# Re-ordering of the shared routing bank (logits, rank, slot inversion) between TensorE and VectorE, with the hand-over from attention to the expert weights

A Trainium2 kernel in raw Bass, reviewed for correctness before it was run.

## The reference

~~~python
import numpy as np
import jax
import jax.numpy as jnp
def _softmax(x, axis=-1):
    return jax.nn.softmax(x, axis=axis)
def _gelu(x):
    return jax.nn.gelu(x, approximate=True)
def _silu(x):
    return jax.nn.silu(x)
def _sigmoid(x):
    return jax.nn.sigmoid(x)
def _layernorm(x, axis=-1, eps=1e-05):
    m = jnp.mean(x, axis=axis, keepdims=True)
    v = jnp.var(x, axis=axis, keepdims=True)
    return (x - m) / jnp.sqrt(v + eps)
def _scatter_add(tgt, idx, src, axis=0):
    return tgt.at[idx].add(src)
def _segment_sum(src, seg, n):
    return jax.ops.segment_sum(src, seg, n)
kernel_name = 'mk_xattn_ffn_d1_seqx_r2_d04bd8'
def setup_inputs(seed: int=0):
    np.random.seed(seed)
    _w = jnp.asarray
    def _rec_inputs():
        import jax
        import jax.numpy as jnp
        _rk = jax.random.key(seed)
        x = 7.22e-05 + 1 * jax.random.normal(jax.random.fold_in(_rk, 1), (4, 2048, 512), jnp.float32)
        _lenS = 2048 - jax.random.randint(jax.random.fold_in(_rk, 7), (4,), 0, max(1, 2048 // 4) + 1, jnp.int32)
        _lenS2 = 77 - jax.random.randint(jax.random.fold_in(_rk, 8), (4,), 0, max(1, 77 // 4) + 1, jnp.int32)
        _ctx_768P = jax.random.normal(jax.random.fold_in(_rk, 11), (4, 16, 384), jnp.float32)
        _ctx_768c = jax.random.dirichlet(jax.random.fold_in(_rk, 511), 0.3 * jnp.ones((16,), jnp.float32), (4, 77))
        _ctx_768t = jnp.einsum('bsk,bkd->bsd', _ctx_768c, _ctx_768P)
        _ctx_768t = _ctx_768t * jax.lax.rsqrt(jnp.mean(jnp.square(_ctx_768t)) + 1e-12) * 0.953939
        ctx_768 = -0.000191848 + 0.999787 * (_ctx_768t + 0.3 * jax.random.normal(jax.random.fold_in(_rk, 611), (4, 77, 384), jnp.float32))
        return (x, ctx_768)
    x, ctx_768 = _rec_inputs()
    def _L0_xattn_setup():
        import jax, jax.numpy as jnp
        import numpy as np
        NUM_HEADS = 16
        CLAMP = 10000.0
        key = jax.random.key(seed)
        ks = jax.random.split(key, 8)
        B, Nq, Nkv, Cq, Ckv = (4, 1024, 1024, 512, 384)
        s_q = 1.0 / np.sqrt(Cq)
        s_kv = 1.0 / np.sqrt(Ckv)
        return {'query': jax.random.normal(ks[0], (B, Nq, Cq), jnp.float32), 'key_value': jax.random.normal(ks[1], (B, Nkv, Ckv), jnp.float32), 'Wq': jax.random.normal(ks[2], (Cq, Cq), jnp.float32) * s_q, 'bq': jnp.zeros((Cq,), jnp.float32), 'Wk': jax.random.normal(ks[3], (Ckv, Cq), jnp.float32) * s_kv, 'bk': jnp.zeros((Cq,), jnp.float32), 'Wv': jax.random.normal(ks[4], (Ckv, Cq), jnp.float32) * s_kv, 'bv': jnp.zeros((Cq,), jnp.float32), 'Wo': jax.random.normal(ks[5], (Cq, Cq), jnp.float32) * s_q, 'bo': jnp.zeros((Cq,), jnp.float32)}
    _L0_xattn_all = _L0_xattn_setup()
    _L0_xattn_in = {k: v for k, v in _L0_xattn_all.items() if k in ('Wq', 'bq', 'Wk', 'bk', 'Wv', 'bv', 'Wo', 'bo')}
    del _L0_xattn_all
    def _L0_ffn_setup():
        import jax, jax.numpy as jnp
        import numpy as np
        import math
        B, S, H = (8, 2048, 512)
        E, I, K = (8, 1024, 2)
        CAP_FACTOR = 1.0
        def _router(x, expert_embeddings):
            dot = jnp.einsum('bsh,eh->bse', x, expert_embeddings)
            n = dot.shape[0] * dot.shape[1]
            dot2 = dot.reshape(n, E)
            vals, idx = jax.lax.top_k(dot2, K)
            rows = jnp.arange(n)[:, None]
            masked = jnp.full_like(dot2, -jnp.inf).at[rows, idx].set(vals)
            return jax.nn.softmax(masked, axis=-1)
        key = jax.random.key(seed)
        k1, k2, k3, k4 = jax.random.split(key, 4)
        def kaiming(k, shape):
            bound = math.sqrt(3.0 / shape[-1])
            return jax.random.uniform(k, shape, jnp.float32, -bound, bound)
        x = jax.random.normal(k1, (B, S, H), jnp.float32)
        expert_embeddings = kaiming(k2, (E, H))
        first_linear = kaiming(k3, (E, I, H))
        second_linear = kaiming(k4, (E, H, I))
        return {'x': x, 'expert_embeddings': expert_embeddings, 'first_linear': first_linear, 'second_linear': second_linear}
    _L0_ffn_all = _L0_ffn_setup()
    _L0_ffn_in = {k: v for k, v in _L0_ffn_all.items() if k in ('expert_embeddings', 'first_linear', 'second_linear')}
    del _L0_ffn_all
    return {'x': x, 'ctx_768': ctx_768, 'L0_xattn_Wq': _L0_xattn_in['Wq'], 'L0_xattn_bq': _L0_xattn_in['bq'], 'L0_xattn_Wk': _L0_xattn_in['Wk'], 'L0_xattn_bk': _L0_xattn_in['bk'], 'L0_xattn_Wv': _L0_xattn_in['Wv'], 'L0_xattn_bv': _L0_xattn_in['bv'], 'L0_xattn_Wo': _L0_xattn_in['Wo'], 'L0_xattn_bo': _L0_xattn_in['bo'], 'L0_ffn_expert_embeddings': _L0_ffn_in['expert_embeddings'], 'L0_ffn_first_linear': _L0_ffn_in['first_linear'], 'L0_ffn_second_linear': _L0_ffn_in['second_linear']}
def reference(x, ctx_768, L0_xattn_Wq, L0_xattn_bq, L0_xattn_Wk, L0_xattn_bk, L0_xattn_Wv, L0_xattn_bv, L0_xattn_Wo, L0_xattn_bo, L0_ffn_expert_embeddings, L0_ffn_first_linear, L0_ffn_second_linear):
    import jax
    import jax.numpy as jnp
    def _L0_xattn_ref(query, key_value, Wq, bq, Wk, bk, Wv, bv, Wo, bo):
        import jax, jax.numpy as jnp
        import numpy as np
        NUM_HEADS = 16
        CLAMP = 10000.0
        B, Nq, Cq = query.shape
        Nkv = key_value.shape[1]
        H = NUM_HEADS
        D = Cq // H
        scale = D ** (-0.5)
        q = (query @ Wq + bq).reshape(B, Nq, H, D).transpose(0, 2, 1, 3)
        k = (key_value @ Wk + bk).reshape(B, Nkv, H, D).transpose(0, 2, 1, 3)
        v = (key_value @ Wv + bv).reshape(B, Nkv, H, D).transpose(0, 2, 1, 3)
        attn = jnp.einsum('bhqd,bhkd->bhqk', q, k) * scale
        attn = jnp.clip(attn, -CLAMP, CLAMP)
        attn = jax.nn.softmax(attn, axis=-1)
        attn = jnp.where(jnp.any(jnp.isnan(attn)), jnp.asarray(1.0 / Nkv, attn.dtype), attn)
        x = jnp.einsum('bhqk,bhkd->bqhd', attn, v).reshape(B, Nq, Cq)
        return x @ Wo + bo
    def _L0_ffn_ref(x, expert_embeddings, first_linear, second_linear):
        import jax, jax.numpy as jnp
        import numpy as np
        import math
        B, S, H = (8, 2048, 512)
        E, I, K = (8, 1024, 2)
        CAP_FACTOR = 1.0
        def _router(x, expert_embeddings):
            dot = jnp.einsum('bsh,eh->bse', x, expert_embeddings)
            n = dot.shape[0] * dot.shape[1]
            dot2 = dot.reshape(n, E)
            vals, idx = jax.lax.top_k(dot2, K)
            rows = jnp.arange(n)[:, None]
            masked = jnp.full_like(dot2, -jnp.inf).at[rows, idx].set(vals)
            return jax.nn.softmax(masked, axis=-1)
        batch, seq, hidden = x.shape
        n_tokens = batch * seq
        expert_capacity = math.ceil(n_tokens / E * CAP_FACTOR)
        weights = _router(x, expert_embeddings)
        ones = (weights > 0).astype(weights.dtype)
        cap_ones = jnp.where(jnp.cumsum(ones, axis=0) <= expert_capacity, ones, 0.0)
        caw = weights * cap_ones
        vals, idx = jax.lax.top_k(caw.T, expert_capacity)
        index = idx.reshape(-1)
        x_flat = x.reshape(n_tokens, hidden)
        tokens = x_flat[index].reshape(E, expert_capacity, hidden)
        inter = jax.nn.relu(jnp.einsum('ech,eih->eci', tokens, first_linear))
        out = jnp.einsum('eci,ehi->ech', inter, second_linear)
        out = out * vals[:, :, None]
        final = jnp.zeros((n_tokens, hidden), x.dtype).at[index].add(out.reshape(-1, hidden))
        return final.reshape(x.shape)
    x = x + _L0_xattn_ref(_layernorm(x, axis=-1), ctx_768, L0_xattn_Wq, L0_xattn_bq, L0_xattn_Wk, L0_xattn_bk, L0_xattn_Wv, L0_xattn_bv, L0_xattn_Wo, L0_xattn_bo)
    x = x + _L0_ffn_ref(_layernorm(x, axis=-1), L0_ffn_expert_embeddings, L0_ffn_first_linear, L0_ffn_second_linear)
    return x
_drawn_inputs = setup_inputs
def setup_inputs(seed=0):
    import zlib
    import numpy as np
    out = dict(_drawn_inputs(seed))
    spreads = {'L0_xattn_bq': (0.0, 0.1),
     'L0_xattn_bk': (0.0, 0.1),
     'L0_xattn_bv': (0.0, 0.1),
     'L0_xattn_bo': (0.0, 0.1)}
    factors = {}
    for name, (base, spread) in spreads.items():
        noise = np.random.default_rng([zlib.crc32(name.encode()), seed]).standard_normal(out[name].shape)
        drawn = base * np.exp(spread * noise) if base else spread * noise
        out[name] = jnp.asarray(drawn.astype(out[name].dtype))
    for name, factor in factors.items():
        out[name] = (out[name] * factor).astype(out[name].dtype)
    return out
~~~

## The kernel before

This version failed with a data race:

~~~text
PsumBankConflict: PSUM bank conflict (core 0): DVE READ(ps) and the earlier PE WRITE(ps) both use PSUM bank 7, partitions 0-31, and nothing orders them: the earlier instruction is PE instruction #5172 and engine DVE is only synchronized with PE instructions through #5168. Two engines may not access one 2048-byte PSUM bank within the same 32-partition quadrant at the same time, reads included and whether or not their bytes overlap (here partitions 0-127 on PE and 0-127 on DVE): the bank is one single-ported RAM per partition and the hardware does not arbitrate. On trn2 the NEFF runs to completion and NRT reports TRAINIUM_NC_ERROR_TYPE_PSUM_COLLISION (NRT_EXEC_COMPLETED_WITH_ERR, code 1004), a colliding read can return corrupted data and a colliding Activation or DVE write is mostly dropped; measured for every pairing of a PE write, an Activation read or write and a DVE read or write in one block, clean across quadrants and across banks. Order the two with a semaphore wait, or put them on different banks. (neuron-cc's scheduler fences such pairs, in a pass concourse does not run; Tile serializes the accesses to each PSUM bank.)
Prior Instruction I-11693 :  PE Matmult out=[dt.float32@ps_set+3840:[[4096, 128], [1, 64]]] in=[dt.float16@put_124_set+448:[[512, 128], [1, 64]], dt.float16@pick_122_set+896:[[1024, 128], [1, 128]]] start_tensor_calc=False stop_tensor_calc=True tile_size=(128, 128) tile_position=(0, 0)  update:S[inv]++1
[cut]
~~~

Parts that the change does not touch are left out, as marked.

~~~python
from contextlib import ExitStack
import numpy as np
import concourse.bass as bass
from concourse import mybir
F32 = mybir.dt.float32
F16 = mybir.dt.float16
BF16 = mybir.dt.bfloat16
I32 = mybir.dt.int32
U32 = mybir.dt.uint32
ALU = mybir.AluOpType
ACT = mybir.ActivationFunctionType
AX_X = mybir.AxisListType.X
RMAX = bass.bass_isa.ReduceOp.max
P = 128
SLAB = 212832
B, SEQ, D = 4, 2048, 512
N = B * SEQ
T = N // P
TG = 2
NG = T // TG
GW = TG * P
TPB = SEQ // P
CK, NKV, HEADS = 384, 77, 16
GK = 4 * NKV
KALL = HEADS * NKV
NCH = (KALL + P - 1) // P
E, I, CAP = 8, 1024, 1024
EPS = 1e-5
CLAMP = 10000.0
DH = 32
PSC = 1024.0
XT = 3
RT = 5
SDB = 3
XO = 5
XR = 528
XB = [2, 2, 4, 8, 16, 16, 16]
RG = [16, 16, 16, 12, 4]
RMAXN = 16
PAIRS = [(g, c) for g in range(4) for c in range(GK * g // P, (GK * (g + 1) - 1) // P + 1)]
PASSES = ((0, 0), (1, 0), (0, 1))
LOADS = "l_k l_wq l_v l_wo l_em l_b3 l_w1 l_w2"
FROM_PE = "early tx q s pv o t2 lg pos inv w1p gT f1 f2"
FROM_ACT = ("kvf n1 hi kb0 xTh qf low e rs phi of x1T bend pick ex w1hi w2hi xn xhi hhi")
FROM_DVE = ("v zero amax scale fact bor lo kb1 own embc lns lna seed1 normv raw mx "
            "cl sm r xTl x1 l2s l2a seed2 lgc dd mask pm sx gd put pickv acc up idx w1x w2x w1y w1s w2s w1lo w2lo "
            "xlo hlo y gt gs")
FROM_POOL = "made vz allmax chain normp qlo olo pz pn plo n2p w1r w2r"
# ... lines 49 to 66 left out
def xattn_moe(nc, x, ctxT, wq, bq, wk, bk, wv, bv, wo, bo, embT, w1T, w2T, out, xrow):
    ctx = ExitStack()
    with ctx:
        slab = ctx.enter_context(nc.sbuf_tensor("slab", [P, SLAB], mybir.dt.uint8))
# ... lines 71 to 201 left out
        ps = ctx.enter_context(nc.psum_tensor("ps", [P, 8, 512], F32))
# ... lines 203 to 210 left out
        S = {n: ctx.enter_context(nc.semaphore(n))
# ... lines 212 to 223 left out
        VB = 16 * len(pieces)
# ... lines 225 to 254 left out
        def attention_done(eng):
# ... lines 256 to 260 left out
            eng.wait_ge(S["o"], T)
            eng.wait_ge(S["lg"], T)
            eng.wait_ge(S["ex"], len(RG))
            eng.wait_ge(S["pn"], T)
# ... lines 265 to 270 left out
        def sync(sp):
# ... lines 272 to 294 left out
            def store_s(R):
                t0, t1 = r_span[R]
                sp.wait_ge(S["gd"], R + 1)
                sp.dma_start(xrow.rearrange("(t p) c -> p t c", p=P)[:, t0:t1, D:XR],
                             stt[:, R % 2, 0:t1 - t0, :]).then_inc(S[f"st_s{R % 2}"], 16)
            def p_T(t):
                if not 0 <= t < T:
# ... lines 302 to 308 left out
            def values_place(b, k):
# ... lines 310 to 312 left out
                if k == 0:
                    sp.wait_ge(S["vz"], b + 1)
                    sp.wait_ge(S["lo"], 4)
                sp.dma_start(vb[lo - P * c:hi - P * c, b, :, n, (h % 4) * DH:(h % 4) * DH + DH],
                             vsh[lo - NKV * h:hi - NKV * h, :, b, DH * head_at(h):DH * (head_at(h) + 1)]
                             ).then_inc(S[f"vb{b}"], 16)
            def load_w(e, m):
                st, w, n = (stage1, w1T, 4) if m == 1 else (stage2, w2T, 8)
                if e:
                    sp.wait_ge(S[f"w{m}lo"], 4 * e)
                elif m == 1:
                    sp.wait_ge(S["pv"], 2 * ((B - 1) * TPB // TG))
# ... lines 325 to 416 left out
        def gpsimd(pool):
            chain = Count(S["chain"])
            def norm_pool(b):
                t0, t1 = x_batch[b]
                n = t1 - t0
                y, v, h, mean = rs1[:, t0:t1], nw[:, 0, 0:n], nw[:, 1, 0:n], mv1[:, t0:t1, 0]
                pool.wait_ge(S["seed1"], b - 2)
                chain.up(pool.tensor_scalar(mean, mean, -1.0, None, ALU.mult))
# ... lines 425 to 464 left out
            def p_norm(t):
                if not 0 <= t < T:
                    return
                if t < 2:
                    pool.wait_ge(S["kb0"], 4)
                    pool.wait_ge(S["kb1"], 4)
                    pool.wait_ge(S["lo"], 4)
                    pool.memset(ph[:, t, :, KALL:NCH * P], 0.0).then_inc(S["pz"], 1)
                pool.wait_ge(S["rs"], t + 1)
# ... lines 474 to 487 left out
            def gather_x(e, s):
                if e and s == 0:
                    pool.wait_ge(S["gt"], e)
                if e:
# ... lines 492 to 494 left out
            def gather_o(e, s):
                if s == 0 and e:
                    for z in range(4):
                        pool.wait_ge(S[f"sc{z}"], 32 * e)
# ... lines 499 to 578 left out
        def scalar(act):
# ... lines 580 to 591 left out
            def values_place(k):
                n, c, h, lo, hi = pieces[k]
                act.dma_start(vb[lo - P * c:hi - P * c, 0, :, n, (h % 4) * DH:(h % 4) * DH + DH],
                              vsh[lo - NKV * h:hi - NKV * h, :, 0, DH * head_at(h):DH * (head_at(h) + 1)]
                              ).then_inc(S["vb0"], 16)
            def ln1_apply(t):
# ... lines 598 to 608 left out
            def tx_hi(t):
                if not 0 <= t < T:
                    return
                G, j = divmod(t, TG)
                if G >= 2 and j == 0:
                    act.wait_ge(S["q"], 4 * (G - 1))
                act.wait_ge(S["tx"], t + 1)
                act.copy(xnT[:, G % 2, 0:4, j * P:(j + 1) * P],
                         bT[:, :].rearrange("p (k n) -> p k n", k=4)).then_inc(S["xTh"], 1)
            def q_hi(G, g):
# ... lines 619 to 622 left out
                if n == 0:
                    act.wait_ge(S["fact"], 1)
                if G >= 2 and g == 0:
                    act.wait_ge(S["s"], TG * (G - 1))
                act.wait_ge(S["q"], n + 1)
# ... lines 628 to 655 left out
            def o_hi(G, half):
# ... lines 657 to 659 left out
                if n == 0:
                    act.wait_ge(S["lo"], 3)
                if G >= 2 and half == 0:
                    act.wait_ge(S["o"], TG * (G - 1))
                act.wait_ge(S["pv"], n + 1)
# ... lines 665 to 668 left out
            def t2_copy(t):
                if not 0 <= t < T:
                    return
                if t:
                    act.wait_ge(S["lg"], t)
                act.wait_ge(S["t2"], t + 1)
                act.copy(x1T[:, :, :].rearrange("p k n -> p (k n)"), bT[:, :]).then_inc(S["x1T"], 1)
            def second_exp(R):
                n = RG[R]
                act.wait_ge(S["dd"], R + 1)
                act.activation(ex[:, 0:n], dd[:, 0:n], ACT.Exp).then_inc(S["ex"], 1)
            def onehot(G):
                t0 = TG * G
                R = span_of[t0]
                j0 = t0 - r_span[R][0]
                act.wait_ge(S["sx"], R + 1)
                if G >= 2:
# ... lines 686 to 726 left out
            def h_hi(e, n, part=None):
                half, ic = divmod(n, 8)
                f = f1_count(e, n, part)
                first, count = (4 * half, 4) if part is None else (4 * half + 2 * part, 2)
                if e and n == 0:
                    act.wait_ge(S["f2"], 8 * e)
                act.wait_ge(S["f1"], f)
# ... lines 734 to 764 left out
            act.wait_ge(S["scale"], 4)
            act.wait_ge(S["lo"], 2)
            act.activation(flat3(vsh[0:NKV, 0]), flat3(vf[0:NKV, :, :]), ACT.Copy, scale=sv[0:NKV]
                           ).then_inc(S["hi"], 1)
            for G in range(-5, NG):
# ... lines 770 to 780 left out
                if G == -4:
                    act.wait_ge(S["vz"], 1)
                    act.wait_ge(S["lo"], 4)
                    for k in range(1, len(pieces), 2):
                        values_place(k)
# ... lines 786 to 788 left out
                if G in (9, 17, 25):
                    second_exp((G - 9) // 8)
                o_hi(G + 1, 0)
                tx_hi(2 * G + 13)
                ln1_apply(2 * G + 15)
                steps(ones, 1)
                s_min(2 * G + 8)
                q_hi(G + 5, 2)
                q_hi(G + 5, 3)
                p_hi(2 * G + 7)
                t2_copy(2 * G + 1)
                s_exp(2 * G + 8)
                steps(ones, 1)
                o_hi(G + 1, 1)
                tx_hi(2 * G + 14)
                r_scale(2 * G + 8)
                steps(ones, 99)
                q_hi(G + 6, 0)
                q_hi(G + 6, 1)
            act.wait_ge(S["lo"], 2)
            act.wait_ge(S["lo"], 4)
            for b in range(B):
                act.wait_ge(S[f"vb{b}"], VB)
            for k in range(4):
                w_hi(0, 1, k)
            second_exp(3)
            for H in range(24, 30):
                steps(onehot(H), 4)
            second_exp(4)
            for s in range(3):
                norm_row(0, s)
                if s:
                    act.wait_ge(S["xn"], s)
                    turn_first(s - 1)
            attention_done(act)
            for n in range(8):
                if n == 0:
                    h_hi(0, 0, 0)
                    turn_first(2)
                    norm_row(0, 3)
                elif n % 2:
                    h_hi(0, n, 0)
                    turn_first(3 + n // 2)
                else:
# ... lines 833 to 836 left out
            for e in range(E):
                for n in range(16):
                    h_hi(e, n, 1 if e == 0 and n < 8 else None)
                    if n in (5, 7, 9, 11):
                        w_hi(e, 2, (n - 5) // 2)
# ... lines 842 to 846 left out
        def tensor(pe):
            free = {"T": None, "A0": None, "A1": None, "M": None}
            def keys_mm(g):
                if g == 0:
# ... lines 851 to 867 left out
            def tx(t):
                if not 0 <= t < T:
                    return
                if free["T"]:
                    pe.wait_ge(*free["T"])
                pe.wait_ge(S["n1"], t + 1)
                for k in range(4):
                    ins = pe.transpose(bT[:, k * P:(k + 1) * P], xnf[:, t % 2, k * P:(k + 1) * P], identf[:, :])
                ins.then_inc(S["tx"], 1)
                free["T"] = S["xTl"], t + 1
            def t2(t):
                if not 0 <= t < T:
                    return
                if free["T"]:
                    pe.wait_ge(*free["T"])
                pe.wait_ge(S["x1"], t + 1)
                for k in range(4):
                    ins = pe.transpose(bT[:, k * P:(k + 1) * P], x1[:, t % XO, k * P:(k + 1) * P], identf[:, :])
                ins.then_inc(S["t2"], 1)
                free["T"] = S["x1T"], t + 1
            def q_mm(G, g):
                if not 0 <= G < NG:
                    return
                n = (0, 1, 1, 0)[g]
                if G == 0 and g == 0:
                    pe.wait_ge(S["lo"], 2)
                if g == 0:
                    pe.wait_ge(S["xTl"], TG * G + TG)
                if free[f"A{n}"]:
                    pe.wait_ge(*free[f"A{n}"])
                for k in range(4):
                    for i, (a, b) in enumerate(PASSES):
                        ins = pe.matmul(bA[n][:, 0:GW], wqh[:, b, k, g * P:(g + 1) * P], xnT[:, G % 2, 4 * a + k, :],
                                        start=(k == 0 and i == 0), stop=(k == 3 and i == 2))
                ins.then_inc(S["q"], 1)
                free[f"A{n}"] = S["qf"], 4 * G + g + 1
            def s_mm(t):
                if not 0 <= t < T:
# ... lines 906 to 925 left out
            def pv_mm(G, half):
# ... lines 927 to 929 left out
                if half == 0:
                    pe.wait_ge(S["pT0"], 16 * (G + 1))
                    pe.wait_ge(S["pT1"], 16 * (G + 1))
                    if G % (TPB // TG) == 0:
                        pe.wait_ge(S[f"vb{b}"], VB)
                if free[f"A{half}"]:
                    pe.wait_ge(*free[f"A{half}"])
                for g in (2 * half, 2 * half + 1):
                    cols = slice(GW * (g % 2), GW * (g % 2 + 1))
# ... lines 939 to 944 left out
                    for i, (j, c, a, d) in enumerate(todo):
                        k = PAIRS.index((g, c))
                        K = min(P, KALL - c * P)
# ... lines 948 to 950 left out
                ins.then_inc(S["pv"], 1)
                free[f"A{half}"] = S["of"], 2 * G + half + 1
            def o_mm(t):
                if not 0 <= t < T:
                    return
                G, j = divmod(t, TG)
                if t == 0:
                    pe.wait_ge(S["l_b3"], 48)
                    pe.wait_ge(S["lo"], 3)
                if free[f"A{j}"]:
                    pe.wait_ge(*free[f"A{j}"])
                pe.matmul(bA[j][:, :], onesb[0:3, :], bo3[0:3, :], start=True, stop=False)
                for g in range(4):
                    if j == 0 and g % 2 == 0:
                        pe.wait_ge(S["olo"], 2 * G + g // 2 + 1)
                    for i, (a, b) in enumerate(((0, 0), (0, 1), (1, 0))):
                        ins = pe.matmul(bA[j][:, :], oT[:, G % 2, a, g, j * P:(j + 1) * P], woh[:, b, g, :],
                                        start=False, stop=(g == 3 and i == 2))
                ins.then_inc(S["o"], 1)
                free[f"A{j}"] = S["x1"], t + 1
            def logits(t):
                if not 0 <= t < T:
                    return
                R = span_of[t]
                j = t - r_span[R][0]
                if t == 0:
                    pe.wait_ge(S["embc"], 2)
                if j == 0 and R:
                    pe.wait_ge(S["lgc"], R)
                if free["M"]:
                    pe.wait_ge(*free["M"])
                    free["M"] = None
                pe.wait_ge(S["x1T"], t + 1)
                for k in range(4):
                    ins = pe.matmul(bM[:, E * j:E * (j + 1)], x1T[:, k, :], embc[:, k, :], start=(k == 0),
                                    stop=(k == 3))
                ins.then_inc(S["lg"], 1)
            def rank(R):
                n = RG[R]
                pos = bM[:, 128:128 + n * E].rearrange("p (j e) -> p j e", j=n)
                pe.wait_ge(S["mask"], R + 1)
                if R:
                    pe.wait_ge(S["pm"], R)
                if free["M"]:
                    pe.wait_ge(*free["M"])
                pe.matmul(pos, trih[:, :], mask[:, 0:n, :], start=True, stop=False)
                for j in range(n - 1):
                    pe.matmul(pos[:, j + 1:, :], onesh[:, :],
                              mask[:, j:j + 1, :].to_broadcast([P, n - 1 - j, E]), start=False, stop=False)
                pe.matmul(pos, onesh[:, :], cumh[:, :].unsqueeze(1).to_broadcast([P, n, E]), start=False,
                          stop=True).then_inc(S["pos"], 1)
                free["M"] = S["pm"], R + 1
            def invert(G):
                late = span_of[TG * G] == len(RG) - 1
                if late:
                    pe.wait_ge(S["pickv"], G - 29)
                else:
                    pe.wait_ge(S["pick"], TG * G + TG)
                pe.wait_ge(S["put"], G + 1)
                if free["M"]:
                    pe.wait_ge(*free["M"])
                for i, (j, k) in enumerate([(j, k) for j in range(TG) for k in range(2)]):
                    ins = pe.matmul(bM[:, 256:320], pick[:, G % 2, j, k, :], put[:, G % 2, j, k, :], start=(i == 0),
                                    stop=(i == 2 * TG - 1))
                ins.then_inc(S["inv"], 1)
                free["M"] = S["acc"], G + 1
            def turn_first(s):
                z = (s + 1) % 4
# ... lines 1019 to 1030 left out
            def ffn1(e, n, part=None):
# ... lines 1032 to 1035 left out
                cols, wide = slice(first * P, (first + count) * P), count * P
                if n == 0 and part != 1:
                    pe.wait_ge(S["w1lo"], 4 * (e + 1))
                if f > 4:
# ... lines 1040 to 1050 left out
                for k in range(4):
                    for i, (a, b) in enumerate(((0, 0), (0, 1), (1, 0))):
                        ins = pe.matmul(hb[z][:, 0:wide], w1s[e % 2][:, a, k, ic * P:(ic + 1) * P],
                                        xT[:, 4 * b + k, cols], start=(k == 0 and i == 0), stop=(k == 3 and i == 2))
                ins.then_inc(S["f1"], 1)
            def ffn2(e, s):
# ... lines 1057 to 1059 left out
                if s == 0 or s == 4:
                    pe.wait_ge(S["hlo"], f1_count(e, 7 if s < 4 else 15, 1 if e == 0 and s < 4 else None))
                if e or s >= 4:
                    pe.wait_ge(S["y"], 8 * e + s - 3)
                for k in range(8):
                    for i, (a, b) in enumerate(((0, 0), (0, 1), (1, 0))):
                        ins = pe.matmul(yb[z][:, :], hT[:, a, k, s * P:(s + 1) * P], w2s[e % 2][:, b, k, :],
                                        start=(k == 0 and i == 0), stop=(k == 7 and i == 2))
                ins.then_inc(S["f2"], 1)
            for g in range(4):
                keys_mm(g)
            pe.wait_ge(S["made"], 5)
            pe.matmul(bM[:, 0:P], onesh[:, :], trih[:, :], start=True, stop=True)
            pe.matmul(bM[:, P:P + TPB], trih[:, :], onesh[:, 0:TPB], start=True, stop=True).then_inc(S["early"], 1)
            values_mm(0)
            values_mm(1)
# ... lines 1076 to 1082 left out
            for k in range(4):
                ins = pe.matmul(bM[:, 0:E], onesf[:, :], embs[:, k, :], start=(k == 0), stop=(k == 3))
            ins.then_inc(S["early"], 1)
            tx(2)
            q_mm(0, 0)
            q_mm(0, 1)
            for G in range(-5, NG):
                if G in (11, 19, 27):
                    rank((G - 11) // 8)
                for H in ones_in(G - 1)[:-1]:
                    invert(H)
                o_mm(2 * G)
                o_mm(2 * G + 1)
                for H in ones_in(G - 1)[-1:]:
                    invert(H)
                t2(2 * G)
                s_mm(2 * G + 8)
                pv_mm(G + 1, 0)
                tx(2 * G + 13)
                logits(2 * G)
                q_mm(G + 5, 2)
                q_mm(G + 5, 3)
                t2(2 * G + 1)
                pv_mm(G + 1, 1)
                tx(2 * G + 14)
                logits(2 * G + 1)
                s_mm(2 * G + 9)
                q_mm(G + 6, 0)
                q_mm(G + 6, 1)
            pe.wait_ge(S["w1x"], 1)
            pe.wait_ge(*free["T"])
            pe.transpose(bT[0:1, 0:P], scr[:, 4:5], identf[:, :]).then_inc(S["w1p"], 1)
            pe.wait_ge(S["w1y"], 1)
            pe.matmul(bT[:, 0:1], xs[0:1, 0, 0:P], scr[0:1, 14:15], start=True, stop=True).then_inc(S["w1p"], 1)
            for H in (22, 23):
                invert(H)
            rank(3)
            for H in range(24, 28):
                invert(H)
            rank(4)
            for H in range(28, NG):
                invert(H)
            turn_first(0)
            turn_first(1)
            for n in range(8):
                ffn1(0, n, 0)
                if n == 0:
                    turn_first(2)
                elif n % 2:
                    turn_first(3 + n // 2)
            turn_first(7)
            for e in range(E):
                for n in range(16):
                    ffn1(e, n, 1 if e == 0 and n < 8 else None)
                for s in range(8):
                    ffn2(e, s)
        def vector(dve):
# ... lines 1140 to 1164 left out
            def norm1(b):
                t0, t1 = x_batch[b]
                n = t1 - t0
                vv, h, y, mean = nw[:, 0, 0:n], nw[:, 1, 0:n], rs1[:, t0:t1], mv1[:, t0:t1, 0]
                if b >= 4:
                    dve.wait_ge(S["normp"], b - 3)
                dve.wait_ge(S["lna"], t1)
                then(dve.tensor_scalar(vv, mv1[:, t0:t1, 1], EPS, None, ALU.add))
                yield
                dve.wait_ge(S["v"], v.n)
# ... lines 1175 to 1212 left out
            def numbers():
                dve.wait_ge(S["early"], 5)
                dve.tensor_scalar(iota[:, :], bM[:, 0:P], -1.0, None, ALU.add)
                dve.tensor_scalar(own[:, :], bM[:, P:P + TPB], -1.0, SEQ + 1.0, ALU.mult,
                                  ALU.add).then_inc(S["own"], 1)
                yield
# ... lines 1219 to 1279 left out
            def s_sub(t, half):
                if t >= SDB and half == 0:
                    dve.wait_ge(S["plo"], t - SDB + 1)
                dve.wait_ge(S["mx"], 2 * t + half + 1)
# ... lines 1284 to 1321 left out
                dve.wait_ge(S["o"], t + 1)
                dve.scalar_tensor_tensor(x1[:, slot, :], bA[t % TG][:, :], co, xr[:, t % RT, :], ALU.mult,
                                         ALU.add).then_inc(S["x1"], 1)
            def ln2_stats(t):
                if not 0 <= t < T:
                    return
                dve.wait_ge(S["x1"], t + 1)
                dve.bn_stats(st6b[:, t % 4, :], x1[:, t % XO, :]).then_inc(S["l2s"], 1)
            def ln2_aggr(t):
                if not 0 <= t < T:
                    return
                dve.wait_ge(S["l2s"], t + 1)
                dve.bn_aggr(mv2[:, t, :], st6b[:, t % 4, :]).then_inc(S["l2a"], 1)
            def routing(R):
                t0, t1 = r_span[R]
                n = t1 - t0
                vv, y, h, o = nw2[:, 0, 0:n], nw2[:, 1, 0:n], nw2[:, 2, 0:n], stt[:, R % 2, 0:n, 0]
                two = lambda a: a[:, 0:n, :].rearrange("p j k -> p (j k)")
                if R >= 2:
                    dve.wait_ge(S[f"st_s{R % 2}"], 16 * (R // 2))
                if R == 0:
                    dve.wait_ge(S["made"], 5)
                dve.wait_ge(S["l2a"], t1)
                then(dve.tensor_scalar(vv, mv2[:, t0:t1, 1], EPS, None, ALU.add))
                yield
                dve.wait_ge(S["v"], v.n)
                then(dve.tensor_scalar(y.bitcast(I32), vv.bitcast(I32), 1, None, ALU.arith_shift_right))
                yield
                dve.wait_ge(S["v"], v.n)
                ins = dve.tensor_scalar(y.bitcast(I32), y.bitcast(I32), -1.0, float(0x5F3759DF), ALU.mult, ALU.add)
                if in_dve[R]:
                    then(ins)
                    yield
                    yield from newton(vv, y, h, o)
                else:
                    ins.then_inc(S["seed2"], 1)
                    yield
                dve.wait_ge(S["lg"], t1)
                dve.tensor_copy(lg[:, 0:n, :], bM[:, 0:n * E].rearrange("p (j e) -> p j e", j=n)
                                ).then_inc(S["lgc"], 1)
                yield
                dve.wait_ge(S["lgc"], R + 1)
                for j in range(n):
                    k = then(dve.max(m8[:, j, :], lg[:, j, :]))
                    if j % 4 == 3:
                        yield
                dve.wait_ge(S["v"], k)
                for j in range(n):
                    k = then(dve.max_index(ix[:, j, :], m8[:, j, :], lg[:, j, :]))
                    if j % 4 == 3:
                        yield
                k = then(dve.tensor_tensor(dd[:, 0:n], m8[:, 0:n, 1], m8[:, 0:n, 0], ALU.subtract))
                yield
                if not in_dve[R]:
                    dve.wait_ge(S["n2p"], R + 1)
                dve.wait_ge(S["v"], k)
                dve.tensor_tensor(dd[:, 0:n], dd[:, 0:n], stt[:, R % 2, 0:n, 0], ALU.mult).then_inc(S["dd"], 1)
                then(dve.scalar_tensor_tensor(stt[:, R % 2, 0:n, 1], mv2[:, t0:t1, 0], -1.0, stt[:, R % 2, 0:n, 0],
                                              ALU.mult, ALU.mult))
                yield
# ... lines 1382 to 1389 left out
            def choice(R):
# ... lines 1391 to 1408 left out
                k = then(dve.reciprocal(gw[:, 0:n, 0], den[:, 0:n]))
                yield
                dve.wait_ge(S["v"], k)
                k = then(dve.tensor_tensor(gw[:, 0:n, 1], gw[:, 0:n, 0], ex[:, 0:n], ALU.mult))
                yield
                dve.wait_ge(S["v"], k)
                k = then(dve.tensor_tensor(flat(own_pm), flat(oh[:, 0:n]), gates2, ALU.mult))
                yield
                dve.wait_ge(S["v"], k)
                dve.tensor_tensor(stt[:, R % 2, 0:n, 2:2 + E], own_pm[:, :, 0, :], own_pm[:, :, 1, :],
                                  ALU.add).then_inc(S["gd"], 1)
                yield
                dve.wait_ge(S["mask"], R + 1)
                k = then(dve.tensor_reduce(cumr[:, :], mask[:, 0:n, :].rearrange("p j e -> p e j"), AX_X, ALU.add))
                yield
            def ranking(R):
                n = RG[R]
                pos = bM[:, 128:128 + n * E].rearrange("p (j e) -> p j e", j=n)
                dve.wait_ge(S["gd"], R + 1)
                dve.wait_ge(S["pos"], R + 1)
                then(dve.tensor_tensor(cumh[:, :], cumh[:, :], cumr[:, :], ALU.add))
                dve.tensor_tensor(pm[:, 0:n, 0, :], oh[:, 0:n, 0, :], pos, ALU.mult)
                dve.tensor_tensor(pm[:, 0:n, 1, :], oh[:, 0:n, 1, :], pos, ALU.mult).then_inc(S["pm"], 1)
                yield
                dve.wait_ge(S["pm"], R + 1)
                k = then(dve.tensor_reduce(pk[:, 0:n, :], pm[:, 0:n, :, :], AX_X, ALU.add))
                yield
                dve.wait_ge(S["v"], k)
                k = then(dve.tensor_scalar(pi[:, 0:n, :], pk[:, 0:n, :], -1.0, None, ALU.add))
                yield
                dve.wait_ge(S["v"], k)
                then(dve.tensor_scalar(hc[:, 1, 0:n, :], pi[:, 0:n, :], 7, None, ALU.bitwise_and))
                then(dve.tensor_scalar(hc[:, 0, 0:n, :], pi[:, 0:n, :], 3, None, ALU.arith_shift_right))
                yield
                if R >= 2:
                    dve.wait_ge(S["pick"], r_span[R - 2][1])
                dve.wait_ge(S["v"], v.n)
                k = then(dve.tensor_copy(hcf[:, 0:n, :], hc[:, 1, 0:n, :]))
# ... lines 1447 to 1452 left out
            def value(G):
                R = span_of[TG * G]
                j0 = TG * G - r_span[R][0]
                col = colf[:, R % 2, j0:j0 + TG, :].rearrange("p j k -> p (j k)")
                if G >= 2:
# ... lines 1458 to 1462 left out
            def late_onehot(G):
                t0 = TG * G
                R = span_of[t0]
                j0 = t0 - r_span[R][0]
                for j in range(TG):
                    row = rowf[:, R % 2, j0 + j, :]
# ... lines 1469 to 1472 left out
            def add_slots(G):
                b = G * TG // TPB
                if G and G % (TPB // TG) == 0:
                    dve.wait_ge(S["up"], b)
                dve.wait_ge(S["inv"], G + 1)
                dve.tensor_tensor(acc[:, :], bM[:, 256:320], acc[:, :], ALU.add).then_inc(S["acc"], 1)
            def next_batch(G):
                if (G + 1) * TG % TPB == 0 and G < NG - 1:
                    dve.wait_ge(S["acc"], G + 1)
                    k = then(dve.tensor_scalar(top[:, :], acc[:, :], 0.0, float(SEQ), ALU.is_gt, ALU.mult))
# ... lines 1483 to 1505 left out
            def weight_scale(e, m):
                n = w_scale(e, m)
                first = e == 0 and m == 1
                r, mm = bT[:, 0:1] if first else scr[:, 10 + n:11 + n], scr[:, 20 + n:21 + n]
                if first:
# ... lines 1511 to 1519 left out
            def w_lo(e, m, k):
                n = w_scale(e, m)
                st = stage1 if m == 1 else stage2
                hi, lo = w_parts(e, m, k)
                dve.wait_ge(S[f"w{m}hi"], 4 * e + k + 1)
                dve.scalar_tensor_tensor(lo, st[:, k * 1024:(k + 1) * 1024], scr[:, 40 + n:41 + n], hi, ALU.mult,
                                         ALU.subtract).then_inc(S[f"w{m}lo"], 1)
            def turn_first(s):
                dve.wait_ge(S["xhi"], s + 1)
# ... lines 1529 to 1591 left out
            dve.scalar_tensor_tensor(ksh[:, 1, :], flat3(kf[:, :, :]), sk, ksh[:, 0, :], ALU.mult,
                                     ALU.subtract).then_inc(S["lo"], 1)
            dve.wait_ge(S["hi"], 2)
            dve.scalar_tensor_tensor(flat3(wqh[:, 1]), flat3(wqf[:, :, :]), sq, flat3(wqh[:, 0]), ALU.mult,
                                     ALU.subtract).then_inc(S["lo"], 1)
            tx_lo(0)
            dve.wait_ge(S["lo"], 1)
            dve.wait_ge(S["zero"], 2)
            for j in range(4):
# ... lines 1601 to 1607 left out
            dve.wait_ge(S["early"], 10)
            dve.tensor_scalar(embm[:, :], bM[:, 0:E], -1.0 / D, None, ALU.mult).then_inc(S["embc"], 1)
            alternate(scale_of(2, 4, 4, 2.0 ** -50))
            ln1_stats(5)
# ... lines 1612 to 1614 left out
            tx_lo(2)
            dve.wait_ge(S["hi"], 3)
            dve.scalar_tensor_tensor(flat3(woh[:, 1]), flat3(wof[:, :, :]), so, flat3(woh[:, 0]), ALU.mult,
                                     ALU.subtract).then_inc(S["lo"], 1)
            dve.wait_ge(S["hi"], 4)
            dve.scalar_tensor_tensor(flat3(vsh[0:NKV, 1]), flat3(vf[0:NKV, :, :]), sv[0:NKV], flat3(vsh[0:NKV, 0]),
                                     ALU.mult, ALU.subtract).then_inc(S["lo"], 1)
            dve.wait_ge(S["scale"], 4)
            dve.wait_ge(S["scale"], 3)
            dve.tensor_scalar(co, isv, iso, 1.0 / PSC, ALU.mult, ALU.mult).then_inc(S["fact"], 1)
            ln1_stats(6)
            ln1_stats(7)
            third, bias = norm1(2), bias_rows()
            route = iter(())
            weights = iter(())
            for G in range(-5, NG):
                if G in (8, 16, 24, 30):
                    route = routing({8: 0, 16: 1, 24: 2, 30: 3}[G])
                if G in (10, 18, 26):
                    steps(route, 99)
                    route = choice((G - 10) // 8)
                if G in (11, 19, 27):
                    route = ranking((G - 11) // 8)
                if G == 29:
                    weights = weight_max(0, 1)
                for H in ones_in(G - 1)[:-1]:
                    add_slots(H)
                residual(2 * G)
                s_sum(2 * G + 7)
                ln2_stats(2 * G)
                steps(route, 2)
                s_recip(2 * G + 7)
                ln2_aggr(2 * G)
                if G == -5:
                    alternate(third, bias)
                residual(2 * G + 1)
                steps(route, 2)
                ln2_stats(2 * G + 1)
                steps(route, 2)
                ln2_aggr(2 * G + 1)
                for H in ones_in(G - 1)[-1:]:
# ... lines 1656 to 1658 left out
                for H in ones_in(G - 1):
                    next_batch(H)
                steps(route, 3)
                if G == -5:
                    for t in range(8, 16):
# ... lines 1664 to 1671 left out
                for H in ones_in(G):
                    value(H)
                steps(route, 2)
                s_recip(2 * G + 8)
                tx_lo(2 * G + 14)
                if -4 <= G < -1:
                    for t in range(5 * G + 38, 5 * G + 41):
                        ln1_stats(t)
                if G == -2:
                    ln1_stats(31)
                    steps(norm1(4), 9)
                if G >= -1:
                    ln1_stats(2 * G + 35)
                if G == 6:
                    steps(norm1(5), 9)
                if G == 14:
                    steps(norm1(6), 9)
                steps(route, 2)
                if G in (10, 18, 26):
                    steps(route, 99)
                steps(weights, 3)
                score(2 * G + 9)
            steps(route, 99)
            add_slots(22)
            add_slots(23)
            next_batch(23)
            alternate(first_max(), choice(3))
            weight_scale(0, 1)
            for k in range(4):
                w_lo(0, 1, k)
            steps(ranking(3), 99)
            value(24)
            value(25)
            last = routing(4)
            add_slots(24)
            steps(last, 4)
            value(26)
            add_slots(25)
            steps(last, 4)
            value(27)
            add_slots(26)
            next_batch(26)
            steps(last, 4)
            value(28)
            add_slots(27)
            steps(last, 99)
            value(29)
            steps(choice(4), 99)
            steps(ranking(4), 99)
            add_slots(28)
            value(30)
            late_onehot(30)
            add_slots(29)
            value(31)
            late_onehot(31)
            add_slots(30)
            add_slots(31)
            dve.wait_ge(S["acc"], NG)
            dve.tensor_scalar(idx[:, :], acc[:, :], -1.0, float(N), ALU.mult, ALU.add).then_inc(S["idx"], 1)
            dve.wait_ge(S["idx"], 1)
# ... lines 1732 to 1743 left out
            for e in range(E):
                for n in range(16):
                    h_lo(e, n, 1 if e == 0 and n < 8 else None)
                    if n == 3:
                        weight_scale(e, 2)
                        gate_scale(e)
                    if n in (5, 7, 9, 11):
                        w_lo(e, 2, (n - 5) // 2)
                    if n == 14 and e + 1 < E:
                        steps(weight_max(e + 1, 1), 9)
                for s in range(8):
# ... lines 1755 to 1782 left out
def build(nc, arrays):
    aps = {}
    for name, a in arrays.items():
        aps[name] = nc.dram_tensor(name, a.shape, mybir.dt.from_np(a.dtype), kind="ExternalInput").ap()
    out = nc.dram_tensor("out_0_dram", (N, D), F32, kind="ExternalOutput").ap()
    xrow = nc.dram_tensor("xrow_dram", (N, XR), F32).ap()
# ... lines 1789 to 1817 left out
~~~

## The change

One PSUM bank, `bM`, holds router logits, rank prefix sums and inverted slots. The change makes each VectorE read of it sit between two TensorE writes: `routing` evacuates the logits as its first step, and the last `logits` of a span leaves `free["M"] = S["lgc"], R + 1` for the next writer. After the main loop, the copy for the last span, `invert(22)`, `invert(23)` and `second_exp(3)` move ahead of the first expert's weight scaling, so the engines meet in one order. `ranking` now waits for VectorE's own count before it reads `cumr`.

~~~diff
--- before.py
+++ after.py
@@ -804,15 +804,14 @@
                 r_scale(2 * G + 8)
                 steps(ones, 99)
                 q_hi(G + 6, 0)
                 q_hi(G + 6, 1)
-            act.wait_ge(S["lo"], 2)
+            second_exp(3)
             act.wait_ge(S["lo"], 4)
             for b in range(B):
                 act.wait_ge(S[f"vb{b}"], VB)
             for k in range(4):
                 w_hi(0, 1, k)
-            second_exp(3)
             for H in range(24, 30):
                 steps(onehot(H), 4)
             second_exp(4)
             for s in range(3):
@@ -974,18 +973,18 @@
                 R = span_of[t]
                 j = t - r_span[R][0]
                 if t == 0:
                     pe.wait_ge(S["embc"], 2)
-                if j == 0 and R:
-                    pe.wait_ge(S["lgc"], R)
                 if free["M"]:
                     pe.wait_ge(*free["M"])
                     free["M"] = None
                 pe.wait_ge(S["x1T"], t + 1)
                 for k in range(4):
                     ins = pe.matmul(bM[:, E * j:E * (j + 1)], x1T[:, k, :], embc[:, k, :], start=(k == 0),
                                     stop=(k == 3))
                 ins.then_inc(S["lg"], 1)
+                if t + 1 == r_span[R][1]:
+                    free["M"] = S["lgc"], R + 1
             def rank(R):
                 n = RG[R]
                 pos = bM[:, 128:128 + n * E].rearrange("p (j e) -> p j e", j=n)
                 pe.wait_ge(S["mask"], R + 1)
@@ -1108,15 +1107,15 @@
                 logits(2 * G + 1)
                 s_mm(2 * G + 9)
                 q_mm(G + 6, 0)
                 q_mm(G + 6, 1)
+            for H in (22, 23):
+                invert(H)
             pe.wait_ge(S["w1x"], 1)
             pe.wait_ge(*free["T"])
             pe.transpose(bT[0:1, 0:P], scr[:, 4:5], identf[:, :]).then_inc(S["w1p"], 1)
             pe.wait_ge(S["w1y"], 1)
             pe.matmul(bT[:, 0:1], xs[0:1, 0, 0:P], scr[0:1, 14:15], start=True, stop=True).then_inc(S["w1p"], 1)
-            for H in (22, 23):
-                invert(H)
             rank(3)
             for H in range(24, 28):
                 invert(H)
             rank(4)
@@ -1336,8 +1335,12 @@
                 t0, t1 = r_span[R]
                 n = t1 - t0
                 vv, y, h, o = nw2[:, 0, 0:n], nw2[:, 1, 0:n], nw2[:, 2, 0:n], stt[:, R % 2, 0:n, 0]
                 two = lambda a: a[:, 0:n, :].rearrange("p j k -> p (j k)")
+                dve.wait_ge(S["lg"], t1)
+                dve.tensor_copy(lg[:, 0:n, :], bM[:, 0:n * E].rearrange("p (j e) -> p j e", j=n)
+                                ).then_inc(S["lgc"], 1)
+                yield
                 if R >= 2:
                     dve.wait_ge(S[f"st_s{R % 2}"], 16 * (R // 2))
                 if R == 0:
                     dve.wait_ge(S["made"], 5)
@@ -1355,12 +1358,8 @@
                     yield from newton(vv, y, h, o)
                 else:
                     ins.then_inc(S["seed2"], 1)
                     yield
-                dve.wait_ge(S["lg"], t1)
-                dve.tensor_copy(lg[:, 0:n, :], bM[:, 0:n * E].rearrange("p (j e) -> p j e", j=n)
-                                ).then_inc(S["lgc"], 1)
-                yield
                 dve.wait_ge(S["lgc"], R + 1)
                 for j in range(n):
                     k = then(dve.max(m8[:, j, :], lg[:, j, :]))
                     if j % 4 == 3:
@@ -1423,9 +1422,9 @@
                 yield
             def ranking(R):
                 n = RG[R]
                 pos = bM[:, 128:128 + n * E].rearrange("p (j e) -> p j e", j=n)
-                dve.wait_ge(S["gd"], R + 1)
+                dve.wait_ge(S["v"], v.n)
                 dve.wait_ge(S["pos"], R + 1)
                 then(dve.tensor_tensor(cumh[:, :], cumh[:, :], cumr[:, :], ALU.add))
                 dve.tensor_tensor(pm[:, 0:n, 0, :], oh[:, 0:n, 0, :], pos, ALU.mult)
                 dve.tensor_tensor(pm[:, 0:n, 1, :], oh[:, 0:n, 1, :], pos, ALU.mult).then_inc(S["pm"], 1)
@@ -1629,8 +1628,9 @@
             weights = iter(())
             for G in range(-5, NG):
                 if G in (8, 16, 24, 30):
                     route = routing({8: 0, 16: 1, 24: 2, 30: 3}[G])
+                    steps(route, 1)
                 if G in (10, 18, 26):
                     steps(route, 99)
                     route = choice((G - 10) // 8)
                 if G in (11, 19, 27):
@@ -1691,8 +1691,10 @@
                     steps(route, 99)
                 steps(weights, 3)
                 score(2 * G + 9)
             steps(route, 99)
+            last = routing(4)
+            steps(last, 1)
             add_slots(22)
             add_slots(23)
             next_batch(23)
             alternate(first_max(), choice(3))
@@ -1701,17 +1703,15 @@
                 w_lo(0, 1, k)
             steps(ranking(3), 99)
             value(24)
             value(25)
-            last = routing(4)
             add_slots(24)
             steps(last, 4)
             value(26)
             add_slots(25)
             steps(last, 4)
             value(27)
             add_slots(26)
-            next_batch(26)
             steps(last, 4)
             value(28)
             add_slots(27)
             steps(last, 99)
~~~

## The check

The check is the build for the chip, then a run in the instruction-level simulator with its race detector on. The run must end, and the outputs must be finite and agree with the reference within bounds. The ways it can end:

A. it passes
B. a data race: two accesses to the same memory (SBUF, PSUM or DRAM) that nothing orders, a PSUM bank conflict among them
C. a semaphore race: a wait that different increments can meet, or an increment or clear that is not ordered with a wait and can change what the wait sees
D. deadlock or hang: instructions wait on each other for ever, whether the build finds the cycle, the simulator stops, or the run times out
E. NaN or inf turns up in an output or on the way
F. wrong values: finite, but they differ from the reference by more than the check allows
G. a read of memory that was never written or still holds another tile's data, or an access out of bounds
H. the build refuses the kernel: no space, an operand or instruction that the hardware rules do not allow, or a check of the builder such as low-precision accumulation
I. the chip stops the program with an error

## The review, before the run

**Bank 7 (`bM`), the reported conflict.** In the routing phase TensorE writes it in `logits`, `rank` and `invert`. In that phase VectorE reads it in the `lg` copy, `ranking` and `add_slots`.
- The copy waits `S["lg"], t1`. The next TensorE writer waits `lgc >= R+1` through `free["M"]`.
- `ranking` waits `pos`, and the next writer waits `pm`. `add_slots` waits `inv`, and the next writer waits `acc`.
- `logits` clears `free["M"]` only after waiting on it. Every one of these reads is therefore bracketed.

The PSUM skill page says a collision goes by bank and quadrant, not by address, so disjoint columns would not have helped. These waits cover the whole bank.

**Loop boundaries.**
- Spans end at t = 15, 31, 47, 59 and 63, that is at TensorE G = 7, 15, 23, 29 and 31.
- VectorE copies at the start of G = 8, 16, 24 and 30, and after the loop.
- At G = 30, `invert` waits for lgc 4. VectorE gives it before its own `add_slots`, needing only `logits(59)` from G = 29. There is no cycle.

**Tail, traced.**
- `logits(63)` leaves lgc 5. VectorE finishes routing 3 (dd = 4), copies (lgc 5), then waits inv 23.
- `invert(22)` needs pick 46, put 23 and lgc 5. `invert(23)` needs acc 23. All of these come from earlier code.
- TensorE then waits `w1x`, which VectorE reaches after `add_slots(23)`. The old order had a cycle here.
- `choice(3)` needs ex 4, and `second_exp(3)` now precedes `w_hi(0,1,k)`, which needs the scale computed after `choice(3)`. That closes a second old cycle.
- `rank(3)` needs mask 4 and acc 24. `invert(24..27)` alternate with `add_slots(24..27)`.
- `onehot(28)` and `onehot(29)` need inv 27 and 28, both reached before `choice(4)` waits for ex 5.
- `rank(4)` needs mask 5 and acc 28, `invert(28)` needs pm 5, and `invert(30)` and `invert(31)` use `pickv`. The chain reaches acc 32.

**Buffers reused.**
- `lg` is single. Routing 4 overwrites it after routing 3's `max_index`, which the later `wait_ge(S["v"], k)` before the `dd` product has already covered. The visible part of `choice(3)` uses `oh`, `gw` and `ex`, not `lg`.
- `dd` is rewritten for R = 4 only after `choice(3)` has waited ex 4, so ScalarE's read is done.
- `ex` is rewritten for R = 3 after dd 4, which follows `choice(2)` on VectorE.
- `stt` still waits `st_s0 >= 32` for R = 4.

**`ranking` wait.** The `cumr` reduction is counted in `v` and issued after the `gd` add. Waiting `v.n` therefore covers the read of `cumr` and the reuse of `pm`. It is stronger than `gd`, and VectorE alone raises `v`. This matters for `choice(4)` followed at once by `ranking(4)`, because the VectorE skill page says same-engine order does not make a read after write safe.

**Removed lines.** `wait_ge(S["lo"], 2)` is implied by 4, since only VectorE raises `lo`. `next_batch(26)` did nothing: 27·2 mod 16 is 6.

**Numerics and shapes.** No arithmetic, access pattern or accumulation flag changes. Each start/stop group in the bank still finishes before the next begins.

**Least trusted.** Routing now runs one step earlier throughout. With R = 0, the `n2p` wait for a pool-computed norm is the 14th step. It moves from the start of G = 9 to the last `steps(route, 2)` of G = 8, before `score(25)`, if the cut lines hold no further step. It would hang only if the pool places that norm behind work that needs `score(25)`. Visible ScalarE work on the scores for G = 8 (`s_min`, `s_exp`, `r_scale`) stops at tile 24, so this looks safe. The pool's order is cut, however, and so are `value`, `late_onehot` and the bank reuse at the start of the FFN. The old version could not get past the tail's cycles, so nothing shows that it ever ran the code after them.

Chances: A 0.61, B 0.13, C 0.03, D 0.12, E 0.01, F 0.05, G 0.03, H 0.01, I 0.01.

Forecast: A

## The result

The version passed the check.

## Why

**From the first `logits` to `invert(31)`, the VectorE reads of `bM` in `routing`, `ranking` and `add_slots` are bracketed on both sides.** The hand-overs of the early reads (`iota`, `own`, `embm`) and of the bank into the FFN lie partly in cut lines.
- The earlier report names the offence. The PE write `ps_set+3840` is bank 7, column 256, which is the output of `invert`. VectorE was "only synchronized with PE instructions through #5168", and the write was #5172. That gap is exactly the four matmuls of one `invert`.
- The read end of that pair is cut from the report. The old logits copy fits: it waited only `S["lg"], t1`, while an `invert` after the last `logits` waited for nothing of the copy.
- Now the last `logits` of a span sets `free["M"] = S["lgc"], R + 1`, and `invert`, `rank` and the next `logits` all wait on `free["M"]`.
- `ranking` and `add_slots` already had `pm` and `acc` in that role.
- The deleted `pe.wait_ge(S["lgc"], R)` is covered. The next span's first `logits` either waits `lgc` itself or follows a writer that did.

**The copy had to move with the wait.**
- In the tail, TensorE reaches `invert(22)` holding `S["lgc"], 5` from `logits(63)`. VectorE runs `last = routing(4)` and `steps(last, 1)` before `add_slots(22)`, which waits `inv` 23.
- Had `routing(4)` stayed after `value(25)`, VectorE would stand at `add_slots(22)` and TensorE at `invert(22)`, each waiting for the other. This was not run.
- `steps(route, 1)` at G = 8, 16, 24 and 30 does the same inside the loop. Spans of 16, 16, 16, 12 and 4 tiles end at tiles 15, 31, 47, 59 and 63. Each copy therefore needs only a `logits` from the trip before.
- Without that line, the copy would follow any `add_slots` of `ones_in(G - 1)[:-1]`. Where that list is not empty, the same circle could close. `ones_in` is cut.

**The single `lg` tile survives the early copy.** Routing 4 overwrites it after `steps(route, 99)` has finished routing 3. That routing's `dve.wait_ge(S["v"], k)` before the `dd` product covers its `max_index` reads.

**Tail order.**
- In code order, TensorE has `invert(22)` and `invert(23)` before the `w1x` and `w1y` waits. VectorE has `add_slots(22)` and `add_slots(23)` before `first_max()`.
- ScalarE has `second_exp(3)` before `w_hi(0, 1, k)`. VectorE has `choice(3)` before `weight_scale(0, 1)`.
- The engines now meet in one order. The old order looks circular in both places, but the deciding waits or the lines that raise their semaphores are in cut lines, and the earlier run reported only the race.

**`ranking` reads `cumr`.** The reduction that writes it is issued after the `gd` increment and counted in `v`, so `wait_ge(S["v"], v.n)` covers it and `gd` alone would not. After `choice(4)`, `ranking(4)` follows at once, so the gap would be bare there. This was not run.

**Dropped lines.** `lo >= 2` follows from `lo >= 4`. `next_batch(26)` emitted nothing, because 27·2 mod 16 is 6.

**Not settled.** The pass shows that the whole set of changes suffices for this check, not that each one was needed. The accuracy margin and the cut bodies of `value`, `first_max` and `choice` are not shown.

## On a chip

The PSUM skill page says a chip raises a collision per bank and 32-partition quadrant whatever the bytes, and the printed waits of the routing phase cover all columns of `bM`, so that ordering should carry over. No chip run is shown, so real DMA and engine timing, and near-tied router logits under the chip's rounding, stay open.

## The review in hindsight

The forecast was right. Two steps decided it. The first was treating `bM` as one bank rather than three column ranges, and pairing each VectorE read with the wait of the next TensorE writer. The second was walking the tail of three engines with values: lgc 5, pick 46, put 23, inv 23, ex 4.

One real flaw: it states as fact "TensorE then waits `w1x`, which VectorE reaches after `add_slots(23)`. The old order had a cycle here". The line that raises `w1x` is not printed. The visible `weights = weight_max(0, 1)` at G == 29, stepped by `steps(weights, 3)`, could raise it inside the loop. In that case the old circle could run through `w1y` instead, whose raising line is not printed either. The closing sentence, that the old version "could not get past the tail's cycles", leans on this guess and on the `ex` cycle, whose deciding waits are also cut; the only old result shown is the race.

The least-trusted place, the `n2p` wait, was counted correctly from the yields, provided `in_dve[0]` is false and the cut lines hold no step: it is the 14th step before and after, and the added `steps(route, 1)` brings that step into G = 8. The pass shows it did no harm in that run.

## What to carry to other kernels

When several kinds of result share a PSUM bank, give every reader a hand-over to the next writer of the bank, whichever columns that writer uses: the skill page puts the conflict at bank and quadrant, and the earlier run failed there. After adding such a wait, find the instruction that satisfies it and check in code order that its engine does not first wait for the writer now held back. A semaphore raised before the last producer of a step does not cover that producer, even on the same engine.
